# Final down projection split into two PSUM groups, with pre-scaled last weight rows and output stores on two DMA queues

A Trainium2 kernel in raw Bass, reviewed for correctness before it was run.

## The reference

~~~python
import numpy as np
import jax
import jax.numpy as jnp
def _softmax(x, axis=-1):
    return jax.nn.softmax(x, axis=axis)
def _gelu(x):
    return jax.nn.gelu(x, approximate=True)
def _silu(x):
    return jax.nn.silu(x)
def _sigmoid(x):
    return jax.nn.sigmoid(x)
def _layernorm(x, axis=-1, eps=1e-05):
    m = jnp.mean(x, axis=axis, keepdims=True)
    v = jnp.var(x, axis=axis, keepdims=True)
    return (x - m) / jnp.sqrt(v + eps)
def _scatter_add(tgt, idx, src, axis=0):
    return tgt.at[idx].add(src)
def _segment_sum(src, seg, n):
    return jax.ops.segment_sum(src, seg, n)
kernel_name = 'mk_audio_tower_d2_tok_audfeat2048_r4_244dca'
def setup_inputs(seed: int=0):
    np.random.seed(seed)
    _w = jnp.asarray
    def _rec_inputs():
        import jax
        import jax.numpy as jnp
        _rk = jax.random.key(seed)
        x = -0.000520686 + 1.00062 * jax.random.normal(jax.random.fold_in(_rk, 1), (64, 375, 1), jnp.float32)
        return x
    x = _rec_inputs()
    def _L0_tok_setup():
        import jax, jax.numpy as jnp
        import numpy as np
        PATCH_LEN = 128
        D_MODEL = 512
        BATCH = 128
        SEQ_LEN = 4096
        FEATURES = 1
        key = jax.random.key(seed)
        k1, k2, k3 = jax.random.split(key, 3)
        x = jax.random.normal(k1, (BATCH, SEQ_LEN, FEATURES), dtype=jnp.float32)
        W = jax.random.normal(k2, (D_MODEL, PATCH_LEN), dtype=jnp.float32) * (1.0 / np.sqrt(PATCH_LEN))
        b = jax.random.normal(k3, (D_MODEL,), dtype=jnp.float32) * 0.01
        return {'x': x, 'W': W, 'b': b}
    _L0_tok_all = _L0_tok_setup()
    _L0_tok_in = {k: v for k, v in _L0_tok_all.items() if k in ('W', 'b')}
    del _L0_tok_all
    def _L0_attn_setup():
        import jax, jax.numpy as jnp
        import numpy as np
        import math
        EPS = 1e-05
        N_HEAD = 16
        def act_quant(x):
            scale = 127.0 / jnp.clip(jnp.max(jnp.abs(x), axis=-1, keepdims=True), EPS)
            q = jnp.clip(jnp.round(x * scale), -128.0, 127.0) / scale
            return x + jax.lax.stop_gradient(q - x)
        def bit_linear(x, W):
            s = jnp.clip(jnp.mean(jnp.abs(W)), EPS)
            Wq = jnp.clip(jnp.round(W / s), -1.0, 1.0) * s
            Wq = W + jax.lax.stop_gradient(Wq - W)
            return x @ Wq.T
        key = jax.random.key(seed)
        ks = jax.random.split(key, 5)
        B, T, C = (2, 512, 512)
        x = jax.random.normal(ks[0], (B, T, C), dtype=jnp.float32)
        std = 1.0 / math.sqrt(C)
        Wq = jax.random.normal(ks[1], (C, C), dtype=jnp.float32) * std
        Wk = jax.random.normal(ks[2], (C, C), dtype=jnp.float32) * std
        Wv = jax.random.normal(ks[3], (C, C), dtype=jnp.float32) * std
        Wp = jax.random.normal(ks[4], (C, C), dtype=jnp.float32) * std
        return {'x': x, 'Wq': Wq, 'Wk': Wk, 'Wv': Wv, 'Wp': Wp}
    _L0_attn_all = _L0_attn_setup()
    _L0_attn_in = {k: v for k, v in _L0_attn_all.items() if k in ('Wq', 'Wk', 'Wv', 'Wp')}
    del _L0_attn_all
    def _L0_ffn_setup():
        import jax, jax.numpy as jnp
        import numpy as np
        B, T, D, F, E, K = (2, 256, 512, 192, 16, 2)
        key = jax.random.key(seed)
        k0, k1, k2, k3, k4 = jax.random.split(key, 5)
        scale = 0.02
        return {'x': jax.random.normal(k0, (B, T, D), dtype=jnp.float32), 'router_w': jax.random.normal(k1, (D, E), dtype=jnp.float32) * scale, 'gate_w': jax.random.normal(k2, (E, D, F), dtype=jnp.float32) * scale, 'up_w': jax.random.normal(k3, (E, D, F), dtype=jnp.float32) * scale, 'down_w': jax.random.normal(k4, (E, F, D), dtype=jnp.float32) * scale}
    _L0_ffn_all = _L0_ffn_setup()
    _L0_ffn_in = {k: v for k, v in _L0_ffn_all.items() if k in ('router_w', 'gate_w', 'up_w', 'down_w')}
    del _L0_ffn_all
    def _L1_attn_setup():
        import jax, jax.numpy as jnp
        import numpy as np
        EMBED_DIM = 512
        N_HEAD = 16
        N_KV_HEAD = 4
        HEAD_DIM = EMBED_DIM // N_HEAD
        GROUP = N_HEAD // N_KV_HEAD
        SCALE = HEAD_DIM ** (-0.5)
        B, T = (2, 512)
        key = jax.random.key(seed)
        ks = jax.random.split(key, 5)
        s = 0.02
        return {'x': jax.random.normal(ks[0], (B, T, EMBED_DIM), jnp.float32), 'Wq': jax.random.normal(ks[1], (EMBED_DIM, EMBED_DIM), jnp.float32) * s, 'Wk': jax.random.normal(ks[2], (EMBED_DIM, N_KV_HEAD * HEAD_DIM), jnp.float32) * s, 'Wv': jax.random.normal(ks[3], (EMBED_DIM, N_KV_HEAD * HEAD_DIM), jnp.float32) * s, 'Wo': jax.random.normal(ks[4], (EMBED_DIM, EMBED_DIM), jnp.float32) * s}
    _L1_attn_all = _L1_attn_setup()
    _L1_attn_in = {k: v for k, v in _L1_attn_all.items() if k in ('Wq', 'Wk', 'Wv', 'Wo')}
    del _L1_attn_all
    def _L1_ffn_setup():
        import jax, jax.numpy as jnp
        import numpy as np
        HIDDEN = 512
        INTER = 2048
        SCALE = 64.0
        def fwht(x):
            orig_shape = x.shape
            n = orig_shape[-1]
            x = x.reshape(-1, n)
            h = 1
            while h < n:
                x = x.reshape(-1, n // (2 * h), 2, h)
                a, b = (x[:, :, 0, :], x[:, :, 1, :])
                x = jnp.stack([a + b, a - b], axis=2).reshape(-1, n)
                h *= 2
            return (x / jnp.sqrt(jnp.asarray(n, x.dtype))).reshape(orig_shape)
        key = jax.random.key(seed)
        ks = jax.random.split(key, 8)
        inp = jax.random.normal(ks[0], (4, 512, HIDDEN), dtype=jnp.float32)
        SU_ug = jnp.where(jax.random.bernoulli(ks[1], 0.5, (HIDDEN,)), 1.0, -1.0).astype(jnp.float32)
        SU_dp = jnp.where(jax.random.bernoulli(ks[2], 0.5, (INTER,)), 1.0, -1.0).astype(jnp.float32)
        Wscale_ug = jax.random.uniform(ks[3], (2 * INTER,), jnp.float32, 0.5, 1.5)
        Wscale_dp = jax.random.uniform(ks[4], (HIDDEN,), jnp.float32, 0.5, 1.5)
        W_up = jax.random.normal(ks[5], (INTER, HIDDEN), dtype=jnp.float32) * 0.02
        W_gate = jax.random.normal(ks[6], (INTER, HIDDEN), dtype=jnp.float32) * 0.02
        W_down = jax.random.normal(ks[7], (HIDDEN, INTER), dtype=jnp.float32) * 0.02
        return {'input': inp, 'SU_ug': SU_ug, 'SU_dp': SU_dp, 'Wscale_ug': Wscale_ug, 'Wscale_dp': Wscale_dp, 'W_up': W_up, 'W_gate': W_gate, 'W_down': W_down}
    _L1_ffn_all = _L1_ffn_setup()
    _L1_ffn_in = {k: v for k, v in _L1_ffn_all.items() if k in ('SU_ug', 'SU_dp', 'Wscale_ug', 'Wscale_dp', 'W_up', 'W_gate', 'W_down')}
    del _L1_ffn_all
    return {'x': x, 'L0_tok_W': _L0_tok_in['W'], 'L0_tok_b': _L0_tok_in['b'], 'L0_attn_Wq': _L0_attn_in['Wq'], 'L0_attn_Wk': _L0_attn_in['Wk'], 'L0_attn_Wv': _L0_attn_in['Wv'], 'L0_attn_Wp': _L0_attn_in['Wp'], 'L0_ffn_router_w': _L0_ffn_in['router_w'], 'L0_ffn_gate_w': _L0_ffn_in['gate_w'], 'L0_ffn_up_w': _L0_ffn_in['up_w'], 'L0_ffn_down_w': _L0_ffn_in['down_w'], 'L1_attn_Wq': _L1_attn_in['Wq'], 'L1_attn_Wk': _L1_attn_in['Wk'], 'L1_attn_Wv': _L1_attn_in['Wv'], 'L1_attn_Wo': _L1_attn_in['Wo'], 'L1_ffn_SU_ug': _L1_ffn_in['SU_ug'], 'L1_ffn_SU_dp': _L1_ffn_in['SU_dp'], 'L1_ffn_Wscale_ug': _L1_ffn_in['Wscale_ug'], 'L1_ffn_Wscale_dp': _L1_ffn_in['Wscale_dp'], 'L1_ffn_W_up': _L1_ffn_in['W_up'], 'L1_ffn_W_gate': _L1_ffn_in['W_gate'], 'L1_ffn_W_down': _L1_ffn_in['W_down']}
def reference(x, L0_tok_W, L0_tok_b, L0_attn_Wq, L0_attn_Wk, L0_attn_Wv, L0_attn_Wp, L0_ffn_router_w, L0_ffn_gate_w, L0_ffn_up_w, L0_ffn_down_w, L1_attn_Wq, L1_attn_Wk, L1_attn_Wv, L1_attn_Wo, L1_ffn_SU_ug, L1_ffn_SU_dp, L1_ffn_Wscale_ug, L1_ffn_Wscale_dp, L1_ffn_W_up, L1_ffn_W_gate, L1_ffn_W_down):
    import jax
    import jax.numpy as jnp
    def _L0_tok_ref(x, W, b):
        import jax, jax.numpy as jnp
        import numpy as np
        PATCH_LEN = 128
        D_MODEL = 512
        BATCH = 128
        SEQ_LEN = 4096
        FEATURES = 1
        B, S, F = x.shape
        P = PATCH_LEN
        stride = P // 2
        starts = jnp.arange(0, S - P + 1, stride)
        idx = starts[:, None] + jnp.arange(P)
        patches = x[:, idx, :].reshape(B, starts.shape[0], P * F)
        patches = patches[:, :, :P]
        return jnp.einsum('bnp,dp->bnd', patches, W) + b
    def _L0_attn_ref(x, Wq, Wk, Wv, Wp):
        import jax, jax.numpy as jnp
        import numpy as np
        import math
        EPS = 1e-05
        N_HEAD = 16
        def act_quant(x):
            scale = 127.0 / jnp.clip(jnp.max(jnp.abs(x), axis=-1, keepdims=True), EPS)
            q = jnp.clip(jnp.round(x * scale), -128.0, 127.0) / scale
            return x + jax.lax.stop_gradient(q - x)
        def bit_linear(x, W):
            s = jnp.clip(jnp.mean(jnp.abs(W)), EPS)
            Wq = jnp.clip(jnp.round(W / s), -1.0, 1.0) * s
            Wq = W + jax.lax.stop_gradient(Wq - W)
            return x @ Wq.T
        B, T, C = x.shape
        H = N_HEAD
        D = C // H
        xq = act_quant(x)
        def heads(t):
            return t.reshape(B, T, H, D).transpose(0, 2, 1, 3)
        q = act_quant(heads(bit_linear(xq, Wq)))
        k = act_quant(heads(bit_linear(xq, Wk)))
        v = act_quant(heads(bit_linear(xq, Wv)))
        scores = jnp.einsum('bhtd,bhsd->bhts', q, k) * (1.0 / math.sqrt(D))
        w = act_quant(jax.nn.softmax(scores, axis=-1))
        y = act_quant(jnp.einsum('bhts,bhsd->bhtd', w, v))
        y = y.transpose(0, 2, 1, 3).reshape(B, T, C)
        y = act_quant(bit_linear(y, Wp))
        return y
    def _L0_ffn_ref(x, router_w, gate_w, up_w, down_w):
        import jax, jax.numpy as jnp
        import numpy as np
        B, T, D, F, E, K = (2, 256, 512, 192, 16, 2)
        scores = jnp.einsum('btd,de->bte', x, router_w).astype(jnp.float32)
        probs = jax.nn.softmax(scores, axis=-1)
        routing_weights, routing_idx = jax.lax.top_k(probs, K)
        routing_weights = routing_weights / jnp.sum(routing_weights, axis=-1, keepdims=True)
        routing_weights = routing_weights.astype(x.dtype)
        one_hot = jax.nn.one_hot(routing_idx, E, dtype=x.dtype)
        combine = jnp.einsum('btk,btke->bte', routing_weights, one_hot)
        g = jnp.einsum('btd,edf->ebtf', x, gate_w)
        u = jnp.einsum('btd,edf->ebtf', x, up_w)
        h = jax.nn.silu(g) * u
        expert_out = jnp.einsum('ebtf,efd->ebtd', h, down_w)
        out = jnp.einsum('ebtd,bte->btd', expert_out, combine)
        return out
    def _L1_attn_ref(x, Wq, Wk, Wv, Wo):
        import jax, jax.numpy as jnp
        import numpy as np
        EMBED_DIM = 512
        N_HEAD = 16
        N_KV_HEAD = 4
        HEAD_DIM = EMBED_DIM // N_HEAD
        GROUP = N_HEAD // N_KV_HEAD
        SCALE = HEAD_DIM ** (-0.5)
        B, T = (2, 512)
        Bq, Tq, C = x.shape
        q = (x @ Wq).reshape(Bq, Tq, N_HEAD, HEAD_DIM).transpose(0, 2, 1, 3)
        k = (x @ Wk).reshape(Bq, Tq, N_KV_HEAD, HEAD_DIM).transpose(0, 2, 1, 3)
        v = (x @ Wv).reshape(Bq, Tq, N_KV_HEAD, HEAD_DIM).transpose(0, 2, 1, 3)
        k = jnp.repeat(k, GROUP, axis=1)
        v = jnp.repeat(v, GROUP, axis=1)
        scores = jnp.einsum('bhqd,bhkd->bhqk', q, k) * SCALE
        causal = jnp.tril(jnp.ones((Tq, Tq), dtype=bool))
        scores = jnp.where(causal[None, None], scores, jnp.finfo(scores.dtype).min)
        probs = jax.nn.softmax(scores, axis=-1)
        atten = jnp.einsum('bhqk,bhkd->bhqd', probs, v)
        atten = atten.transpose(0, 2, 1, 3).reshape(Bq, Tq, C)
        out = atten @ Wo
        return out
    def _L1_ffn_ref(input, SU_ug, SU_dp, Wscale_ug, Wscale_dp, W_up, W_gate, W_down):
        import jax, jax.numpy as jnp
        import numpy as np
        HIDDEN = 512
        INTER = 2048
        SCALE = 64.0
        def fwht(x):
            orig_shape = x.shape
            n = orig_shape[-1]
            x = x.reshape(-1, n)
            h = 1
            while h < n:
                x = x.reshape(-1, n // (2 * h), 2, h)
                a, b = (x[:, :, 0, :], x[:, :, 1, :])
                x = jnp.stack([a + b, a - b], axis=2).reshape(-1, n)
                h *= 2
            return (x / jnp.sqrt(jnp.asarray(n, x.dtype))).reshape(orig_shape)
        n = SU_ug.shape[0]
        x = input.reshape(-1, n)
        x = fwht(x * SU_ug) / SCALE
        x_up = x @ W_up.T * (Wscale_ug[:INTER] * SCALE)
        x_gate = x @ W_gate.T * (Wscale_ug[INTER:] * SCALE)
        x = jax.nn.silu(x_gate) * x_up
        x = fwht(x * SU_dp) / SCALE
        x = x @ W_down.T * (Wscale_dp * SCALE)
        return x.reshape(input.shape)
    h = _L0_tok_ref(x, L0_tok_W, L0_tok_b)
    h = h + _L0_attn_ref(_layernorm(h, axis=-1), L0_attn_Wq, L0_attn_Wk, L0_attn_Wv, L0_attn_Wp)
    h = h + _L0_ffn_ref(_layernorm(h, axis=-1), L0_ffn_router_w, L0_ffn_gate_w, L0_ffn_up_w, L0_ffn_down_w)
    h = h + _L1_attn_ref(_layernorm(h, axis=-1), L1_attn_Wq, L1_attn_Wk, L1_attn_Wv, L1_attn_Wo)
    h = h + _L1_ffn_ref(_layernorm(h, axis=-1), L1_ffn_SU_ug, L1_ffn_SU_dp, L1_ffn_Wscale_ug, L1_ffn_Wscale_dp, L1_ffn_W_up, L1_ffn_W_gate, L1_ffn_W_down)
    return h
_drawn_inputs = setup_inputs
def setup_inputs(seed=0):
    import zlib
    import numpy as np
    out = dict(_drawn_inputs(seed))
    spreads = {}
    factors = {'L0_tok_b': 4.865,
     'L0_ffn_router_w': 2.884,
     'L0_ffn_gate_w': 2.741,
     'L0_ffn_up_w': 2.699,
     'L0_ffn_down_w': 2.697,
     'L1_attn_Wq': 3.617,
     'L1_attn_Wk': 3.624}
    for name, (base, spread) in spreads.items():
        noise = np.random.default_rng([zlib.crc32(name.encode()), seed]).standard_normal(out[name].shape)
        drawn = base * np.exp(spread * noise) if base else spread * noise
        out[name] = jnp.asarray(drawn.astype(out[name].dtype))
    for name, factor in factors.items():
        out[name] = (out[name] * factor).astype(out[name].dtype)
    return out
~~~

## The kernel before

This version passed the check below.

Parts that the change does not touch are left out, as marked.

~~~python
from contextlib import ExitStack
import concourse.bass as bass
from concourse import mybir
F32, F32R, BF16 = mybir.dt.float32, mybir.dt.float32r, mybir.dt.bfloat16
I8, I16 = mybir.dt.int8, mybir.dt.int16
ALU = mybir.AluOpType
ACT = mybir.ActivationFunctionType
AX = mybir.AxisListType.X
P = 128
TILES = 2
TOK = TILES * P
T = 4
C = 512
KC = C // P
HALF = P // 2
H, D = 16, 32
KV = 4
GRP = H // KV
QKV1 = C + 2 * KV * D
E, F = 16, 192
GU = 2 * F
MAIN = 2 * P
REST = GU - MAIN
UNITS = 3 * E // 2
PAIRS = E // 2
MOE_F32 = 4 * KC * GU + 2 * 3 * C
I = 2048
FC = I // P
FCH = KC * 2 * P
LN_EPS, Q_EPS = 1e-5, 1e-5
MAGIC = 12582912.0
FMAX = 3.4028234663852886e38
K_ID, K_H, K_REP, K_MASK, K_MNEG, K_REV = 0, 128, 256, 768, 832, 896
K_COLS = 912
class Order:
# ... lines 36 to 41 left out
    def settle(self, tile=None):
        self.eng.wait_ge(self.sem, self.n if tile is None else self.of[tile])
def tower(nc, patches, tok_w, tok_b, att_w, router, moe_gu, moe_dn, l1_w, vec_cols, ws_dp, ffn_w,
          down_w, consts, out):
    with ExitStack() as ctx:
        def sb(name, shape, dt=F32, scope=ctx):
            return scope.enter_context(nc.sbuf_tensor(f"s_{name}", shape, dt))
        def sem(name):
            return ctx.enter_context(nc.semaphore(name))
        bank = [ctx.enter_context(nc.psum_tensor(f"bank{i}", [P, 512], F32)) for i in range(8)]
# ... lines 52 to 57 left out
        with ExitStack() as tail_scope:
            w1_hi = sb("w1_hi", [P, KC, QKV1], F32R, tail_scope)
            w1_lo = sb("w1_lo", [P, KC, QKV1], F32R, tail_scope)
        sb("tail", [P, FC * FCH - MOE_F32])
        big_raw = sb("big_raw", [P, 4 * KC * C])
        with ExitStack() as raw_scope:
            wd_hi = sb("wd_hi", [P, 4, C], F32R, raw_scope)
            wd_lo = sb("wd_lo", [P, 4, C], F32R, raw_scope)
            half_rotated = sb("half_rotated", [P, 4, TOK], F32, raw_scope)
        with ExitStack() as raw_scope:
# ... lines 68 to 76 left out
        swap_f = sb("swap_f", [P, P])
        wsdp = sb("wsdp", [P, C])
        con = sb("con", [P, K_REP])
        ident = con[:, K_ID:K_ID + P]
# ... lines 81 to 84 left out
        had = sb("had", [P, P], F32R)
        cols = sb("cols", [P, KC + 3 * FC])
        su_c = cols[:, 0:KC]
        sudp_c, wsu_c, wsg_c = (cols[:, KC + n * FC:KC + (n + 1) * FC] for n in range(3))
        stats = sb("stats", [P, TILES, 6])
        mv = sb("mv", [P, TILES, 2])
# ... lines 91 to 102 left out
        ld_ffn = [sem(f"ld_ffn{g}") for g in range(4)]
        stored = sem("stored")
        dve_ord, act_ord = sem("dve_ord"), sem("act_ord")
        con_ready, pool_con = sem("con_ready"), sem("pool_con")
        emb_done, var_ready, rstd_ready, h_kept = sem("emb_done"), sem("var_ready"), sem("rstd_ready"), sem("h_kept")
        half_ready, side_done = sem("half_ready"), sem("side_done")
        abs_done, tot_done, tern_ready = sem("abs_done"), sem("tot_done"), sem("tern_ready")
# ... lines 110 to 114 left out
        tern_done, seen_ready, qk_done = sem("tern_done"), sem("seen_ready"), sem("qk_done")
        qx_ready, qxt_done, qxt_ready, qkv0_done = sem("qx_ready"), sem("qxt_done"), sem("qxt_ready"), sem("qkv0_done")
        scl_done = sem("scl_done")
        arg_ready, exp_done = sem("arg_ready"), sem("exp_done")
        xn_ready, xnt_done, xt_hi_ready, xt_ready = sem("xn_ready"), sem("xnt_done"), sem("xt_hi_ready"), sem("xt_ready")
        proj_done = sem("proj_done")
        rw_ready, rw_hi_ready = sem("rw_ready"), sem("rw_hi_ready")
        guh_ready, resth_ready, gu_ready = sem("guh_ready"), sem("resth_ready"), sem("gu_ready")
        dnh_ready, dn_ready, dn_chunk, dn_done = sem("dnh_ready"), sem("dn_ready"), sem("dn_chunk"), sem("dn_done")
        gu_done, silu_done, mul_done, scaled_done = sem("gu_done"), sem("silu_done"), sem("mul_done"), sem("scaled_done")
        ht_done, hth_ready, h_ready, fold_done = sem("ht_done"), sem("hth_ready"), sem("h_ready"), sem("fold_done")
        w1h_ready, w1_ready = sem("w1h_ready"), sem("w1_ready")
        qkv1_done, q1_ready, kv1_ready = sem("qkv1_done"), sem("q1_ready"), sem("kv1_ready")
        swap1_done, val_ready = sem("swap1_done"), sem("val_ready")
        xf_done, xfh_ready, xf_ready = sem("xf_done"), sem("xfh_ready"), sem("xf_ready")
        su_done, su_ready, diag_ready = sem("su_done"), sem("su_ready"), sem("diag_ready")
        fwh_ready, fw_ready, fg_done, fu_done = sem("fwh_ready"), sem("fw_ready"), sem("fg_done"), sem("fu_done")
        fsilu, fglu = sem("fsilu"), sem("fglu")
        turn_done, turned, hd_read = sem("turn_done"), sem("turned"), sem("hd_read")
        u_raw, u_hi, u_ready, wdh_ready, wd_ready, down_done = sem("u_raw"), sem("u_hi"), sem("u_ready"), sem("wdh_ready"), sem("wd_ready"), sem("down_done")
        out_ready, pe_wake = sem("out_ready"), sem("pe_wake")
        h_ready0 = sem("h_ready0")
        o1h_ready, o1_ready = sem("o1h_ready"), sem("o1_ready")
        XT_BANK = (1, 2, 1, 2, 1)
        TURNS = (0, 1, 4, 5, 8, 9, 12, 13, 10, 14, 11, 15, 2, 6, 3, 7)
        TURN_BANK = (3, 7, 5, 3, 7, 3, 7, 3, 5, 1, 5, 1, 5, 0, 4, 0)
        TURNS_FIRST = 8
        UNIT = [(e, t) for p in range(PAIRS - 1) for e in (2 * p, 2 * p + 1) for t in range(TILES)] \
            + [(e, t) for t in range(TILES) for e in (E - 2, E - 1)]
        UNIT_BANK = (1, 5, 3, 2)
        DN_AT = (0, 2, 1)
        WARM, GAP, FILL = (18, 24), 20, 7
        UP_HALF = 0.5 + 2.0 ** -24
        A, B, L, M = {}, {}, {}, {}
        with ExitStack() as s:
            B["w_hi"] = [sb(f"w_hi{j}", [P, KC, GU + (0 if j else E)], F32R, s) for j in range(2)]
            B["w_lo"] = [sb(f"w_lo{j}", [P, KC, GU + (0 if j else E)], F32R, s) for j in range(2)]
            with ExitStack() as s2:
                A["patches"] = sb("patches", [P, TOK], F32, s2)
                A["tok_w"] = sb("tok_w", [P, C], F32, s2)
                A["tern_p"] = sb("tern_p", [P, KC, C], F32R, s2)
                A["side"] = [sb(f"side{j}", [P, KC, C], BF16, s2) for j in range(3, 5)]
                A["asum"] = sb("asum", [P, 4], F32, s2)
# ... lines 158 to 161 left out
                A["z"] = sb("z0", [P, TILES, C], F32, s2)
                A["by_pos"] = A["z"][:, 0, 0:TOK]
                A["qx"] = sb("qx", [P, TILES, C], BF16, s2)
                A["qxt"] = sb("qxt", [P, TILES, KC, P], BF16, s2)
# ... lines 166 to 211 left out
        att_raw = [big_raw[:, m * KC * C:(m + 1) * KC * C].rearrange("p (k n) -> p k n", k=KC) for m in range(4)]
        down_raw = big_raw[:, :].rearrange("p (f n) -> p f n", f=FC)
        qkv1_raw = l1_raw[:, 0:KC * QKV1].rearrange("p (k n) -> p k n", k=KC)
        o1_raw = l1_raw[:, KC * QKV1:].rearrange("p (k n) -> p k n", k=KC)
# ... lines 216 to 222 left out
        def side_of(m, n):
            at = 2 * m + n if m < 3 else n
            if at < 5:
                return (sides + A["side"])[at][:]
# ... lines 227 to 242 left out
        def value_bank(t, k):
            return bank[2] if k >= 2 else tb(t, 2)
        def unit_bank(i):
            return bank[UNIT_BANK[i % 4]]
# ... lines 247 to 251 left out
        def ht_count(p, t, last=True):
            return 2 * p + t + 1 + (1 if (p, t) == (PAIRS - 1, 1) and last else 0)
        def ht_bank(p, t, c):
            return bank[3] if (p, t, c) == (PAIRS - 1, 1, 0) else bank[6 + t]
        def every_other(ap, i):
            return ap[:].rearrange("p (a b) n -> p a b n", a=2)[:, :, i]
        def half_of(ap, i):
            return ap[:, 2 * i:2 * i + 2, :]
        def u_count(c):
            return c // 2 + 1
        def wd_of(f):
            if f < 8:
                return (f,) if f < 4 else ()
            q = f // 4 - 1
            return ((), (4 * q,), (4 * q + 1,), (4 * q + 2,) if f == FC - 1 else (4 * q + 2, 4 * q + 3))[f % 4]
        key16 = prod0[:].rearrange("p t s c -> p (t s c)").bitcast(I16)
        prod16 = key16[:, 0:TILES * T * C].rearrange("p (t a c n) -> p t a c n", t=TILES, a=TILES, c=2)
        fold16 = key16[:, TILES * T * C:TILES * T * (C + C // 2)].rearrange("p (g d) -> p g d", d=D // 2)
        def heads(ap):
            return ap.rearrange("p (h d) -> p h d", h=H)
        def over_d(ap):
            return ap.unsqueeze(2).to_broadcast([P, H, D])
        def over_s(ap):
            return ap.unsqueeze(2).to_broadcast([P, TILES, T, H])
        block = ctx.enter_context(nc.Block())
        def tb(t, n):
            return bank[4 * t + n]
        def tern_bank(k):
            return bank[(0, 4, 2, 6)[k]]
        @block.sync
        def _(sp):
            def down_part(g):
                at = slice(4 * g * C, 4 * (g + 1) * C)
                sp.dma_start(big_raw[:, at], down_w[:, at]).then_inc(ld_down[g], 16)
            sp.dma_start(bias_row[:], tok_b).then_inc(ld_bias, 16)
            sp.dma_start(A["patches"][:], patches).then_inc(ld_in, 16)
            sp.dma_start(A["tok_w"][:], tok_w).then_inc(ld_tok, 16)
            for m in range(4):
                if m == 2:
                    sp.dma_start(con[:], consts[:, 0:K_REP]).then_inc(ld_con, 16)
                sp.dma_start(big_raw[:, m * KC * C:(m + 1) * KC * C], att_w[m]).then_inc(ld_att[m], 16)
            sp.dma_start(cols[:], vec_cols).then_inc(ld_small, 16)
            sp.dma_start(router_raw[:], router).then_inc(ld_small, 16)
            sp.dma_start(rev[:], consts[:, K_REV:K_REV + E]).then_inc(ld_rev, 16)
            for e in range(2):
                sp.dma_start(moe_gu_raw(e), moe_gu[e]).then_inc(ld_gu[e], 16)
            for n, (ready, moved) in enumerate(((k16_ready, k_swapped), (v16_ready, v_swapped))):
                sp.wait_ge(ready, TILES)
                x, y = A["qkv"][1 + n], A["swapped"][n]
                sp.dma_start(y[0:HALF], x[HALF:P]).then_inc(moved, 16)
                sp.dma_start(y[HALF:P], x[0:HALF]).then_inc(moved, 16)
                if n == 0:
                    sp.wait_ge(side_done, 6)
                    for g in range(3):
                        down_part(g)
            sp.dma_start(moe_dn_raw(0), moe_dn[0]).then_inc(ld_dn[0], 16)
            for e in range(2, 4):
                sp.dma_start(moe_gu_raw(e), moe_gu[e]).then_inc(ld_gu[e], 16)
            sp.dma_start(moe_dn_raw(1), moe_dn[1]).then_inc(ld_dn[1], 16)
            sp.dma_start(wsdp[:], ws_dp.to_broadcast([P, C])).then_inc(ld_small, 16)
            sp.wait_ge(side_done, 8)
            down_part(3)
            sp.dma_start(l1_raw[:], l1_w).then_inc(ld_l1, 16)
            for p in range(2, PAIRS):
                for e in (2 * p, 2 * p + 1):
                    sp.wait_ge(gu_ready, e - 3)
                    sp.dma_start(moe_gu_raw(e), moe_gu[e]).then_inc(ld_gu[e % 4], 16)
                sp.wait_ge(dn_ready, p - 1)
                sp.dma_start(moe_dn_raw(p), moe_dn[p]).then_inc(ld_dn[p % 2], 16)
            sp.wait_ge(gu_ready, E)
            sp.wait_ge(dn_ready, PAIRS + 2)
            for g in range(4):
                if g == 2:
                    sp.wait_ge(qkv1_done, 2 * TILES)
                sp.dma_start(ffn_raw[:, 4 * g * FCH:4 * (g + 1) * FCH], ffn_w[g]).then_inc(ld_ffn[g], 16)
            by_pos = out.rearrange("t (b s) c -> s (t b) c", s=T)
            for t in range(TILES):
                sp.wait_ge(out_ready, t + 1)
                for j in range(2):
                    sp.dma_start(by_pos[2 * t + j], h[j * HALF:(j + 1) * HALF, t, :]).then_inc(stored, 16)
            sp.wait_ge(stored, 16 * T)
        @block.gpsimd
        def _(pool):
            def rsqrt(n):
                for t in range(TILES):
                    pool.wait_ge(var_ready, TILES * n + t + 1)
                    pool.tensor_tensor(rstd[:, t:t + 1], vare[:, t:t + 1], neg_half[:], ALU.pow).then_inc(rstd_ready, 1)
            pool.memset(neg_half[:], -0.5).then_inc(pool_con, 1)
            pool.memset(onesf[:], 1.0).then_inc(con_ready, 1)
            pool.wait_ge(pool_con, 1)
            rsqrt(0)
            pool.wait_ge(ld_con, 16)
            pool.tensor_copy(ident_b[:], ident).then_inc(con_ready, 1)
            pool.tensor_copy(had[:], con[:, K_H:K_H + P]).then_inc(con_ready, 1)
            for j in range(2):
                pool.tensor_copy(swap_f[:, j * HALF:(j + 1) * HALF], ident[:, (1 - j) * HALF:(2 - j) * HALF]
                                 ).then_inc(con_ready, 1)
            pool.wait_ge(rw_hi_ready, 1)
            pool.tensor_tensor(router_part("w_lo"), router_raw[:], router_part("w_hi").bitcast(F32), ALU.subtract).then_inc(rw_ready, 1)
            rsqrt(1)
            rsqrt(2)
            rsqrt(3)
        @block.scalar
        def _(act):
# ... lines 356 to 377 left out
            def turned_back(i):
                act.wait_ge(turn_done, i + 1)
                act.copy(down_raw[:, TURNS[i], :], bank[TURN_BANK[i]][:]).then_inc(turned, 1)
            def main_high(e):
                act.wait_ge(ld_gu[e % 4], 16 * (e // 4 + 1))
# ... lines 383 to 425 left out
            def dn_high(p):
                act.wait_ge(ld_dn[p % 2], 16 * (p // 2 + 1))
                act.wait_ge(*((dn_done, 2 * p) if p else (proj_done, TILES)))
                act.copy(B["dn_hi"][:], moe_dn_raw(p)).then_inc(dnh_ready, 1)
            def last_dn_high(c):
                p = PAIRS - 1
                act.wait_ge(ld_dn[p % 2], 16 * (p // 2 + 1))
                act.wait_ge(*((dn_chunk, c + 1) if c < 2 else (dn_done, 2 * p)))
                act.copy(B["dn_hi"][:, DN_AT[c], :], moe_dn_raw(p)[:, DN_AT[c], :]).then_inc(dnh_ready, 1)
            def gate_silu(i):
# ... lines 436 to 475 left out
            for p in range(2, PAIRS - 1):
# ... lines 477 to 484 left out
                if p < 2 + KC:
                    w1_high(p - 2)
                else:
                    act.wait_ge(w1_ready, KC)
                    act.copy(half_of(L["o_hi"], 0), half_of(o1_raw, 0)).then_inc(o1h_ready, 1)
# ... lines 490 to 532 left out
            act.wait_ge(proj_done, 3)
            act.copy(h[:, 0, :], tb(0, 3)[:]).then_inc(h_kept, 1)
            exp(3, L["sc"][:, 2, 1, 0:4], L["sc"][:, 3, 1, 0:4])
            turned_back(11)
# ... lines 537 to 546 left out
            high_half(9, bank[2], 1)
            scaled_identity(0)
            act.wait_ge(xnt_done, 10)
            act.copy(xt_hi[:, :, 0:P], bank[1][:].rearrange("p (k n) -> p k n", k=KC)).then_inc(xt_hi_ready, 1)
            turned_back(13)
            scaled_identity(1)
            turned_back(14)
            high_half(11, bank[5], 0)
            high_half(12, bank[3], 1)
            turned_back(15)
            for n in range(2):
                act.wait_ge(xf_done, n + 1)
                act.activation(M["xf_hi"][:, 2 * n:2 * n + 2, :], tb(n, 2)[:].rearrange("p (k n) -> p k n", k=2),
                               ACT.Copy, scale=float(C) ** -0.5).then_inc(xfh_ready, 1)
            act.wait_ge(xn_ready, 8)
            act.copy(h[:, 1, :], tb(1, 3)[:]).then_inc(h_kept, 1)
            def wd_high(c):
                if c == 0:
                    act.wait_ge(fold_done, 1)
                if c >= 4:
                    act.wait_ge(down_done, c - 3)
                act.copy(wd_hi[:, c % 4, :], down_raw[:, c, :]).then_inc(wdh_ready, 1)
            def u_high(g):
                if g >= 2:
                    act.wait_ge(down_done, 4 * (g - 1))
                for i in range(2):
                    act.wait_ge(u_raw, 2 * g + i + 1)
                    act.copy(half_of(M["u_hi"][g % 2], i), half_of(M["u"], i)).then_inc(u_hi, 1)
            for f in range(FC):
                j = f % 2
                act.wait_ge(fg_done, f + 1)
                act.activation(M["silu"][j][:], tb(j, 0)[:, 0:TOK], ACT.Silu, scale=wsg_c[:, f:f + 1]
                               ).then_inc(fsilu, 1)
                if f + 2 < FC:
                    f_high(f + 2)
                if f >= 4 and f % 4 == 2:
                    u_high(f // 4 - 1)
                for c in wd_of(f):
                    wd_high(c)
            wd_high(FC - 5)
            wd_high(FC - 4)
            u_high(FC // 4 - 1)
            for c in range(FC - 3, FC):
                wd_high(c)
        @block.tensor
        def _(pe):
            def transposes(n, src, t):
                pe.wait_ge(xn_ready, n + 1)
                for k in range(KC):
                    last = pe.transpose(tb(t, XT_BANK[n // 2])[:, k * P:(k + 1) * P], src[:, t, k * P:(k + 1) * P], ident)
                last.then_inc(xnt_done, 1)
            def split_products(dst, x, w_hi, w_lo, first=True, last=True):
                x_hi, x_lo = x
                pe.matmul(dst, x_hi, w_hi, start=first, stop=False)
                pe.matmul(dst, x_hi, w_lo, start=False, stop=False)
                return pe.matmul(dst, x_lo, w_hi, start=False, stop=last)
            def high_products(dst, t, w_hi, w_lo, first=True):
                for k in range(KC):
                    pe.matmul(dst, xt(k, t)[0], w_hi(k), start=(first and k == 0), stop=False)
                    pe.matmul(dst, xt(k, t)[0], w_lo(k), start=False, stop=False)
            def low_products(dst, t, w_hi):
                for k in range(KC):
                    last = pe.matmul(dst, xt(k, t)[1], w_hi(k), start=False, stop=(k == KC - 1))
                return last
            def xt(k, t):
                return xt_hi[:, k, t * P:(t + 1) * P], xt_lo[:, k, t * P:(t + 1) * P]
# ... lines 613 to 623 left out
            def turn(i):
# ... lines 625 to 628 left out
                if earlier:
                    pe.wait_ge(turned, earlier[-1] + 1)
                pe.matmul(bank[TURN_BANK[i]][:], con[:, K_H:K_H + P], down_raw[:, TURNS[i], :], start=True, stop=True
                          ).then_inc(turn_done, 1)
            pe.wait_ge(con_ready, 1)
# ... lines 634 to 639 left out
            for t in range(TILES):
                pe.matmul(tb(t, 0)[:], A["by_pos"][:, t * P:(t + 1) * P], A["tok_w"][:], start=True, stop=True
                          ).then_inc(emb_done, 1)
            def weight_total(m, dst):
# ... lines 644 to 703 left out
            for t in range(TILES):
                pe.wait_ge(turned, t + 1)
                for c in range(2):
                    pe.wait_ge(val0_ready, 2 * t + c + 1)
# ... lines 708 to 758 left out
            def dn(p, t, a=0, b=3):
# ... lines 760 to 770 left out
                if b == 3:
                    last.then_inc(dn_done, 1)
            pe.wait_ge(h_ready0, TILES)
            pe.wait_ge(rw_ready, 1)
            pe.wait_ge(resth_ready, 1)
# ... lines 776 to 788 left out
            unit_products(1, 1, False, True)
            pe.wait_ge(turned, TURNS_FIRST)
            unit(2)
            unit(3)
# ... lines 793 to 843 left out
            queries_high(0)
            pe.wait_ge(turned, 9)
            transposes(5, L["xn"], 1)
            queries_low(0)
# ... lines 848 to 892 left out
            def lane_transform(j, x, first):
# ... lines 894 to 896 left out
                return last
            pe.wait_ge(turned, 12)
            scaled_transposes(0, range(KC), bank[1])
            for i in range(13, 16):
                turn(i)
            pe.wait_ge(turned, 13)
            pe.wait_ge(h_kept, 1)
            scaled_transposes(1, (0, 1), bank[5])
            scaled_transposes(1, (2, 3), bank[3])
# ... lines 906 to 912 left out
            def ffn_gu(f):
                j = f % 2
                pe.wait_ge(fw_ready, f + 1)
                if f >= 2:
                    pe.wait_ge(fsilu, f - 1)
                    pe.wait_ge(fglu, f - 1)
                else:
                    pe.wait_ge(turned, FC - f)
                def by_high(n, k):
                    for w in ("w_hi", "w_lo"):
                        pe.matmul(tb(j, n)[:, 0:TOK], M[w][j][:, k, n * P:(n + 1) * P], M["xf_hi"][:, k, :],
                                  start=(w == "w_hi" and k == 0), stop=False)
                if f == 0:
                    for part in range(2):
                        pe.wait_ge(xfh_ready, part + 1)
                        for n in range(2):
                            for k in (2 * part, 2 * part + 1):
                                by_high(n, k)
                else:
                    for n in range(2):
                        for k in range(KC):
                            by_high(n, k)
                for n, done in ((0, fg_done), (1, fu_done)):
                    for k in range(KC):
                        if f == 0 and n == 0 and k % 2 == 0:
                            pe.wait_ge(xf_ready, k // 2 + 1)
                        last = pe.matmul(tb(j, n)[:, 0:TOK], M["w_hi"][j][:, k, n * P:(n + 1) * P], M["xf_lo"][:, k, :],
                                         start=False, stop=(k == KC - 1))
                    last.then_inc(done, 1)
            def down_tile(c, t):
                x = tuple(M[n][c // 4 % 2][:, c % 4, t * P:(t + 1) * P] for n in ("u_hi", "u_lo"))
                return split_products(tb(t, 2)[:], x, wd_hi[:, c % 4, :], wd_lo[:, c % 4, :], c == 0, c == FC - 1)
            def down(c):
                pe.wait_ge(wd_ready, c + 1)
                pe.wait_ge(u_ready, u_count(c))
                for t in range(TILES):
                    last = down_tile(c, t)
                last.then_inc(down_done, 1)
            for f in range(FC):
                ffn_gu(f)
                if f >= 7:
                    down(f - 7)
            for c in range(9, FC - 4):
                down(c)
            for t in range(TILES):
                for c in range(FC - 4, FC):
                    if t == 0:
                        pe.wait_ge(wd_ready, c + 1)
                        pe.wait_ge(u_ready, u_count(c))
                    last = down_tile(c, t)
                last.then_inc(down_done, 1)
        @block.vector
        def _(dve):
            o = Order(dve, dve_ord)
            def moments(t, src=None):
                o.settle(t)
                o.mark(dve.bn_stats(stats[:, t, :], h[:, t, :] if src is None else src), t)
                o.settle(t)
                o.mark(dve.bn_aggr(mv[:, t, :], stats[:, t, :]), t)
                o.settle(t)
                dve.tensor_scalar(vare[:, t:t + 1], mv[:, t, 1:2], LN_EPS, None, ALU.add).then_inc(var_ready, 1)
            def normalised(n, t, xn, src=None):
                dve.wait_ge(rstd_ready, TILES * n + t + 1)
                return dve.tensor_scalar(xn[:, t, :], h[:, t, :] if src is None else src, mv[:, t, 0:1], rstd[:, t:t + 1],
                                         ALU.subtract, ALU.mult)
            def centred(t, src):
                o.settle(t)
                o.mark(dve.scalar_tensor_tensor(M["xn"][:, t, :], src, mv[:, t, 0:1], su_row[:], ALU.subtract, ALU.mult), t)
            def across_chunks(t):
                xn, y = M["xn"], M["y"]
                half = C // 2
                o.settle(t)
                o.mark(dve.tensor_tensor(y[:, 0:half], xn[:, t, 0:half], xn[:, t, half:C], ALU.add), t)
                o.mark(dve.tensor_tensor(y[:, half:C], xn[:, t, 0:half], xn[:, t, half:C], ALU.subtract), t)
                o.settle(t)
                even, odd = (y[:].rearrange("p (a b n) -> p a b n", a=2, b=2)[:, :, i] for i in range(2))
                to = xn[:, t, :].rearrange("p (a b n) -> p a b n", a=2, b=2)
                o.mark(dve.tensor_tensor(to[:, :, 0], even, odd, ALU.add), t)
                o.mark(dve.tensor_tensor(to[:, :, 1], even, odd, ALU.subtract), t)
                o.settle(t)
                dve.sem_inc(xn_ready, 1)
            def rounded(dst, src):
                return dve.tensor_scalar(dst, src, MAGIC, -MAGIC, ALU.add, ALU.add)
            def xt_low(n):
                t = n % TILES
# ... lines 998 to 1009 left out
            for j, (keep, off) in enumerate(((0.0, -FMAX), (1.0, 0.0))):
                dve.memset(seen01[j * HALF:(j + 1) * HALF, 0:1], keep).then_inc(seen_ready, 1)
                dve.memset(seen01[j * HALF:(j + 1) * HALF, 1:2], off).then_inc(seen_ready, 1)
            dve.wait_ge(ld_in, 16)
            dve.tensor_copy(A["by_pos"].rearrange("p (i b) -> p i b", i=T),
                            A["patches"][:].rearrange("p (b i) -> p i b", i=T)).then_inc(by_pos_ready, 1)
            dve.wait_ge(bias_ready, 1)
            def embedded(t):
                dve.wait_ge(emb_done, t + 1)
                o.mark(dve.tensor_tensor(h[:, t, :], tb(t, 0)[:], bias[:], ALU.add), t)
            def token_scale(t):
                o.settle(t)
# ... lines 1022 to 1026 left out
            def token_round(t):
                o.settle(t)
                o.mark(dve.tensor_scalar(z[:, t, :], A["xn"][:, t, :], am[:, 2, t:t + 1], MAGIC, ALU.mult, ALU.add), t)
                o.settle(t)
                dve.tensor_scalar(A["qx"][:, t, :], z[:, t, :], -MAGIC, None, ALU.add).then_inc(qx_ready, 1)
            def transposed_out(t):
                dve.wait_ge(qxt_done, t + 1)
# ... lines 1034 to 1117 left out
            two = prod16.rearrange("p t a c (h d) -> p (t a c h) d", h=H)
            dve.tensor_tensor(fold16, two[:, :, 0:D // 2], two[:, :, D // 2:D], ALU.add).then_inc(qk_done, 1)
            dve.wait_ge(qk_done, 3)
            o.mark(dve.tensor_reduce(sc[:, 0].rearrange("p t s h -> p (t s h)"), fold16, AX, ALU.add))
# ... lines 1122 to 1141 left out
            for t in range(TILES):
                for c, vals in enumerate((v16, A["swapped"][1])):
                    dve.wait_ge(*((v_swapped, 32) if c else (v16_ready, TILES)))
                    w = sc[:, 3, t].rearrange("p (a c) h -> p a c h", c=2)[:, :, c, :].unsqueeze(3).to_broadcast([P, TILES, H, D])
                    dve.tensor_tensor(prod[:, t].rearrange("p (a c) (h d) -> p a c h d", c=2, h=H)[:, :, c],
# ... lines 1147 to 1169 left out
            for t in range(TILES):
# ... lines 1171 to 1186 left out
                dve.scalar_tensor_tensor(h[:, t, :], q16[:, t, :], m[:, 3], h[:, t, :], ALU.mult, ALU.add
                                         ).then_inc(h_ready0, 1)
                dve.wait_ge(h_ready0, t + 1)
                moments(t)
            xt_low(2)
# ... lines 1192 to 1280 left out
            def fold_step(n):
                g, step = 4 * (n // 9), n % 9
                s0, s1, s2, s3 = fold_of(g)
                if n == 0:
                    for part in ld_down:
                        dve.wait_ge(part, 16)
                    dve.wait_ge(turned, TURNS_FIRST)
                to, a, b, op = ((fold, s0, s2, ALU.add), (s2, s0, s2, ALU.subtract),
                                (s0, s1, s3, ALU.add), (s3, s1, s3, ALU.subtract),
# ... lines 1290 to 1408 left out
            def weighted_values(t):
                for s in range(2 * t + 2):
                    w = sc[:, 1, t, s, :].rearrange("p (g r) -> p g r", g=KV).unsqueeze(3).to_broadcast([P, KV, GRP, D])
                    ins = dve.tensor_tensor(grouped(prod[:, t, s, :]), keys_of(t, s, 1), w, ALU.mult)
                    if s < 2:
                        ins.then_inc(val_ready, 1)
                    else:
                        o.mark(ins, t)
                if t == 1:
                    o.settle(t)
                    dve.tensor_tensor(prod[:, t, 2, :], prod[:, t, 2, :], prod[:, t, 3, :], ALU.add).then_inc(val_ready, 1)
            dve.wait_ge(seen_ready, 4)
            products(0)
# ... lines 1422 to 1427 left out
            def low_half(count, src, half):
                dve.wait_ge(xt_hi_ready, count)
                dve.tensor_tensor(half_of(xt_lo, half)[:, :, P:TOK],
                                  src[:, half * 2 * P:(half + 1) * 2 * P].rearrange("p (k n) -> p k n", k=2),
                                  half_of(xt_hi, half)[:, :, P:TOK].bitcast(F32), ALU.subtract).then_inc(xt_ready, 1)
            dve.wait_ge(h_kept, 1)
            moments(0)
            dve.wait_ge(xnt_done, 9)
# ... lines 1436 to 1457 left out
            def within_pairs(g):
                dve.wait_ge(fglu, 4 * g + 4)
                even, odd = M["h"][g % 2][:, 0:4:2, :], M["h"][g % 2][:, 1:4:2, :]
                o.mark(dve.tensor_tensor(half_rotated[:, 0:2], even, odd, ALU.add))
                dve.tensor_tensor(half_rotated[:, 2:4], even, odd, ALU.subtract).then_inc(hd_read, 1)
            def across_pairs(g):
                o.settle()
                dve.wait_ge(hd_read, g + 1)
                if g >= 1:
                    dve.wait_ge(u_ready, 2 * g)
                for i, op in enumerate((ALU.add, ALU.subtract)):
                    dve.tensor_tensor(half_of(M["u"], i), every_other(half_rotated, 0), every_other(half_rotated, 1),
                                      op).then_inc(u_raw, 1)
# ... lines 1471 to 1473 left out
                    dve.tensor_tensor(half_of(M["u_lo"][g % 2], i), half_of(M["u"], i),
                                      half_of(M["u_hi"][g % 2], i).bitcast(F32), ALU.subtract).then_inc(u_ready, 1)
            def wd_low(c):
                dve.wait_ge(wdh_ready, c + 1)
                dve.tensor_tensor(wd_lo[:, c % 4, :], down_raw[:, c, :], wd_hi[:, c % 4, :].bitcast(F32),
                                  ALU.subtract).then_inc(wd_ready, 1)
            o.settle()
            for f in range(FC):
                j = f % 2
                dve.wait_ge(fsilu, f + 1)
                dve.wait_ge(fu_done, f + 1)
                if f >= 8:
                    dve.wait_ge(hd_read, f // 4 - 1)
                dve.scalar_tensor_tensor(M["h"][f // 4 % 2][:, f % 4, :], tb(j, 1)[:, 0:TOK], wsu_c[:, f:f + 1], M["silu"][j][:],
                                         ALU.mult, ALU.mult).then_inc(fglu, 1)
                if f + 2 < FC:
                    f_low(f + 2)
                if f >= 4 and f % 4 < 3:
                    (within_pairs, across_pairs, u_low)[f % 4](f // 4 - 1)
                for c in wd_of(f):
                    wd_low(c)
            within_pairs(FC // 4 - 1)
            wd_low(FC - 5)
            across_pairs(FC // 4 - 1)
            wd_low(FC - 4)
            u_low(FC // 4 - 1)
            for c in range(FC - 3, FC):
                wd_low(c)
            for t in range(TILES):
                dve.wait_ge(down_done, FC - 4 + t + 1)
                if t == 1:
                    dve.wait_ge(h_kept, 2)
                y = M["u"][:, 2 * t:2 * t + 2, :].rearrange("p a n -> p (a n)")
                o.mark(dve.tensor_tensor(y, tb(t, 2)[:], wsdp[:], ALU.mult), t)
                o.settle(t)
                dve.tensor_tensor(h[:, t, :], y, h[:, t, :], ALU.add).then_inc(out_ready, 1)
            dve.wait_ge(out_ready, TILES)
def _tables(np):
    i = np.arange(P)
    con = np.zeros((P, K_COLS), np.float32)
    con[:, K_ID:K_ID + P] = np.eye(P)
    bits = np.array([[bin(a & b).count("1") for b in range(P)] for a in range(P)])
    con[:, K_H:K_H + P] = 1 - 2 * (bits % 2)
    for s in range(T):
        con[:, K_REP + s * P:K_REP + (s + 1) * P] = (i[:, None] // T == i[None, :] // T) & (i[:, None] % T == s)
        seen = (s <= i % T)[:, None].astype(np.float32)
        con[:, K_MASK + s * H:K_MASK + (s + 1) * H] = seen
        con[:, K_MNEG + s * H:K_MNEG + (s + 1) * H] = np.where(seen > 0, 0.0, -FMAX)
    con[:, K_REV:K_REV + E] = E - np.arange(E)
    return con
def kernel(**inputs):
    import numpy as np
    import concourse.bacc as bacc
    from concourse.bass_utils import run_bass_kernel_spmd
    a = {n: np.asarray(v) for n, v in inputs.items()}
    x = a["x"][:, :, 0]
    def chunked(w):
# ... lines 1531 to 1554 left out
    arrays["ws_dp"] = a["L1_ffn_Wscale_dp"][None, :]
    gate, up = (chunked(a[f"L1_ffn_{n}"].T).reshape(P, KC, FC, P) for n in ("W_gate", "W_up"))
    arrays["ffn_w"] = np.stack([gate, up], 3).reshape(P, KC, 4, FC // 4, 2 * P).transpose(2, 0, 3, 1, 4).reshape(4, P, -1)
    arrays["down_w"] = chunked(a["L1_ffn_W_down"].T).reshape(P, -1)
    arrays["consts"] = _tables(np)
    arrays = {n: np.ascontiguousarray(v) for n, v in arrays.items()}
    nc = bacc.Bacc("TRN2", target_bir_lowering=False, num_devices=1)
    args = {n: nc.dram_tensor(n, v.shape, mybir.dt.from_np(v.dtype), kind="ExternalInput").ap()
            for n, v in arrays.items()}
    out = nc.dram_tensor("out", (TILES, P, C), F32, kind="ExternalOutput").ap()
# ... lines 1565 to 1568 left out
~~~

## The change

The change shortens the tail after the last down-projection matmul. Chunks 0–11 accumulate in `tb(t, 2)`, and are scaled by `wsdp` and added to `h` while the tensor engine works on chunks 12–15 in `tb(t, 3)`. The weight rows of those last four chunks are multiplied by `wsdp` ahead of time, in idle vector slots at `SCALED_AT`, so only one add per tile remains at the end. The output stores are shared between the sync and scalar queues, and `down(7)` moves behind the last gate/up product.

~~~diff
--- before.py
+++ after.py
@@ -132,9 +132,10 @@
         fsilu, fglu = sem("fsilu"), sem("fglu")
         turn_done, turned, hd_read = sem("turn_done"), sem("turned"), sem("hd_read")
         u_raw, u_hi, u_ready, wdh_ready, wd_ready, down_done = sem("u_raw"), sem("u_hi"), sem("u_ready"), sem("wdh_ready"), sem("wd_ready"), sem("down_done")
         out_ready, pe_wake = sem("out_ready"), sem("pe_wake")
-        h_ready0 = sem("h_ready0")
+        h_ready0, rows_scaled = sem("h_ready0"), sem("rows_scaled")
+        SCALED_AT = (7, 8, 11, 12)
         o1h_ready, o1_ready = sem("o1h_ready"), sem("o1_ready")
         XT_BANK = (1, 2, 1, 2, 1)
         TURNS = (0, 1, 4, 5, 8, 9, 12, 13, 10, 14, 11, 15, 2, 6, 3, 7)
         TURN_BANK = (3, 7, 5, 3, 7, 3, 7, 3, 5, 1, 5, 1, 5, 0, 4, 0)
@@ -272,8 +273,9 @@
         def over_d(ap):
             return ap.unsqueeze(2).to_broadcast([P, H, D])
         def over_s(ap):
             return ap.unsqueeze(2).to_broadcast([P, TILES, T, H])
+        by_pos = out.rearrange("t (b s) c -> s (t b) c", s=T)
         block = ctx.enter_context(nc.Block())
         def tb(t, n):
             return bank[4 * t + n]
         def tern_bank(k):
@@ -323,13 +325,11 @@
             for g in range(4):
                 if g == 2:
                     sp.wait_ge(qkv1_done, 2 * TILES)
                 sp.dma_start(ffn_raw[:, 4 * g * FCH:4 * (g + 1) * FCH], ffn_w[g]).then_inc(ld_ffn[g], 16)
-            by_pos = out.rearrange("t (b s) c -> s (t b) c", s=T)
             for t in range(TILES):
                 sp.wait_ge(out_ready, t + 1)
-                for j in range(2):
-                    sp.dma_start(by_pos[2 * t + j], h[j * HALF:(j + 1) * HALF, t, :]).then_inc(stored, 16)
+                sp.dma_start(by_pos[2 * t], h[0:HALF, t, :]).then_inc(stored, 16)
             sp.wait_ge(stored, 16 * T)
         @block.gpsimd
         def _(pool):
             def rsqrt(n):
@@ -564,8 +564,10 @@
                 if c == 0:
                     act.wait_ge(fold_done, 1)
                 if c >= 4:
                     act.wait_ge(down_done, c - 3)
+                if c >= FC - 4:
+                    act.wait_ge(rows_scaled, c - FC + 5)
                 act.copy(wd_hi[:, c % 4, :], down_raw[:, c, :]).then_inc(wdh_ready, 1)
             def u_high(g):
                 if g >= 2:
                     act.wait_ge(down_done, 4 * (g - 1))
@@ -587,8 +589,12 @@
             wd_high(FC - 4)
             u_high(FC // 4 - 1)
             for c in range(FC - 3, FC):
                 wd_high(c)
+            for t in range(TILES):
+                act.wait_ge(out_ready, t + 1)
+                act.dma_start(by_pos[2 * t + 1], h[HALF:P, t, :]).then_inc(stored, 16)
+            act.wait_ge(stored, 16 * T)
         @block.tensor
         def _(pe):
             def transposes(n, src, t):
                 pe.wait_ge(xn_ready, n + 1)
@@ -940,21 +946,23 @@
                                          start=False, stop=(k == KC - 1))
                     last.then_inc(done, 1)
             def down_tile(c, t):
                 x = tuple(M[n][c // 4 % 2][:, c % 4, t * P:(t + 1) * P] for n in ("u_hi", "u_lo"))
-                return split_products(tb(t, 2)[:], x, wd_hi[:, c % 4, :], wd_lo[:, c % 4, :], c == 0, c == FC - 1)
+                return split_products(tb(t, 2 if c < FC - 4 else 3)[:], x, wd_hi[:, c % 4, :], wd_lo[:, c % 4, :],
+                                      c in (0, FC - 4), c in (FC - 5, FC - 1))
             def down(c):
                 pe.wait_ge(wd_ready, c + 1)
                 pe.wait_ge(u_ready, u_count(c))
                 for t in range(TILES):
                     last = down_tile(c, t)
                 last.then_inc(down_done, 1)
             for f in range(FC):
                 ffn_gu(f)
-                if f >= 7:
+                if 7 <= f < FC - 2:
                     down(f - 7)
-            for c in range(9, FC - 4):
+            for c in range(7, FC - 4):
                 down(c)
+            pe.wait_ge(h_kept, 2)
             for t in range(TILES):
                 for c in range(FC - 4, FC):
                     if t == 0:
                         pe.wait_ge(wd_ready, c + 1)
@@ -1491,23 +1499,33 @@
                 if f >= 4 and f % 4 < 3:
                     (within_pairs, across_pairs, u_low)[f % 4](f // 4 - 1)
                 for c in wd_of(f):
                     wd_low(c)
+                if f in SCALED_AT:
+                    row = down_raw[:, FC - 4 + SCALED_AT.index(f), :]
+                    if f == SCALED_AT[0]:
+                        dve.wait_ge(turned, FC)
+                    dve.tensor_tensor(row, row, wsdp[:], ALU.mult).then_inc(rows_scaled, 1)
             within_pairs(FC // 4 - 1)
             wd_low(FC - 5)
             across_pairs(FC // 4 - 1)
             wd_low(FC - 4)
             u_low(FC // 4 - 1)
             for c in range(FC - 3, FC):
                 wd_low(c)
+            dve.wait_ge(down_done, FC - 4)
+            dve.wait_ge(h_kept, 2)
+            for t in range(TILES):
+                y = M["u"][:, 2 * t:2 * t + 2, :].rearrange("p a n -> p (a n)")
+                o.mark(dve.tensor_tensor(y, tb(t, 2)[:], wsdp[:], ALU.mult), t)
+            for t in range(TILES):
+                y = M["u"][:, 2 * t:2 * t + 2, :].rearrange("p a n -> p (a n)")
+                o.settle(t)
+                o.mark(dve.tensor_tensor(h[:, t, :], y, h[:, t, :], ALU.add), t)
             for t in range(TILES):
                 dve.wait_ge(down_done, FC - 4 + t + 1)
-                if t == 1:
-                    dve.wait_ge(h_kept, 2)
-                y = M["u"][:, 2 * t:2 * t + 2, :].rearrange("p a n -> p (a n)")
-                o.mark(dve.tensor_tensor(y, tb(t, 2)[:], wsdp[:], ALU.mult), t)
-                o.settle(t)
-                dve.tensor_tensor(h[:, t, :], y, h[:, t, :], ALU.add).then_inc(out_ready, 1)
+                o.settle(t)
+                dve.tensor_tensor(h[:, t, :], tb(t, 3)[:], h[:, t, :], ALU.add).then_inc(out_ready, 1)
             dve.wait_ge(out_ready, TILES)
 def _tables(np):
     i = np.arange(P)
     con = np.zeros((P, K_COLS), np.float32)
~~~

## The check

The check is the build for the chip, then a run in the instruction-level simulator with its race detector on. The run must end, and the outputs must be finite and agree with the reference within bounds. The ways it can end:

A. it passes
B. a data race: two accesses to the same memory (SBUF, PSUM or DRAM) that nothing orders, a PSUM bank conflict among them
C. a semaphore race: a wait that different increments can meet, or an increment or clear that is not ordered with a wait and can change what the wait sees
D. deadlock or hang: instructions wait on each other for ever, whether the build finds the cycle, the simulator stops, or the run times out
E. NaN or inf turns up in an output or on the way
F. wrong values: finite, but they differ from the reference by more than the check allows
G. a read of memory that was never written or still holds another tile's data, or an access out of bounds
H. the build refuses the kernel: no space, an operand or instruction that the hardware rules do not allow, or a check of the builder such as low-precision accumulation
I. the chip stops the program with an error

## The review, before the run

**`M["u"]` reused as `y` (least trusted).**
- Before, `y` was written after `down_done >= 13`. The tensor engine signals that only after `pe.wait_ge(u_ready, u_count(c))` for c = 12..15, so up to `u_ready` 8. The old wait therefore ordered the two `u_low(3)` reads of `M["u"]` before the write.
- Now the write follows `dve.wait_ge(down_done, FC - 4)`, which is 12. `down(11)` waits only `u_count(11)` = 6, which is the end of `u_low(2)`.
- `u_low(3)` raises `u_ready` to 7 and 8. It reads `half_of(M["u"], i)`, and `y` for t = i overwrites exactly that half.
- Scalar reads of `M["u"]` are closed if the elided head of `u_low` waits on `u_hi`, as its structure implies.
- The vector engine's own reads have no closing wait. After `u_low(3)` come `wd_low(13..15)`, which wait on `wdh_ready`. The scalar side of that needs `down_done` up to 12 and `rows_scaled`, never `u_ready` 7 or 8. `h_kept` is older, and the first `o.settle` comes after both `y` writes.
- So this is a write-after-read on one engine without a semaphore. The unchanged code guards the same pair: `across_pairs` has `dve.wait_ge(u_ready, 2 * g)` before it writes `M["u"]`, and its only purpose is the earlier `u_low` reads. `M["h"]` gets the same treatment with `hd_read`.
- In-order hardware would very likely give the right values. A detector that orders instructions only through semaphores would report it.

**Banks 3 and 7.** They held the residual. `pe.wait_ge(h_kept, 2)` follows the scalar copies out. The tile 1 copy waits `xn_ready >= 8`, after the vector reads of that tile. Bank 3 also held `scaled_transposes(1, (2, 3), bank[3])`; its readers produce `xt`, which the tensor engine needs before `xf`. Gate/up uses banks 0, 1, 4 and 5. Safe.

**Accumulation groups.** `c in (0, FC - 4)` starts and `c in (FC - 5, FC - 1)` stops, one group per bank. The early `y` reads banks 2 and 6 while banks 3 and 7 are written. No bank is shared.

**Scaled rows.** f = 7, 8, 11, 12 scale rows 12..15. `dve.wait_ge(turned, FC)` orders them after all 16 turned rows. Earlier folds are covered by `o.settle()` before the loop or by the turn chain. The scalar engine waits `c - FC + 5` = 1..4 against four increments. `wd_low` reads a scaled row only after `wdh_ready`, so that read is ordered through the scalar engine. `wsdp` had no wait beside its old use, so its load must have been ordered earlier.

**Deadlock.**
- Inside the loop the tensor engine now runs `down(0..6)`.
- The scalar engine's deepest need inside the loop is `wd_high(10)` at f = 15, with `down_done >= 7`. `down(6)` after f = 13 supplies it.
- `wd_high(11)` needs 8, from `down(7)` after `ffn_gu(15)`, whose waits (`fsilu`, `fglu` 14) are met.
- `u_high(3)` needs 8 and `wd_high(15)` needs 12. All are reachable.
- `down_done` ends at 12 + 2 = 14, matching waits 13 and 14.

**h.** The early add waits `h_kept` 2. `o.settle(t)` stands between `y` and the first add, and between the first and second add. `out_ready` rises only on the second add.

**Stores.** Two DMAs from each of two queues give 4 × 16 = 64, the full `16 * T` that both engines wait for. The halves of `h` and the `by_pos` rows are disjoint and indexed as before. A plain DMA from the scalar queue is allowed.

**Numerics.** `wsdp` scales output columns, so scaling the weights first is algebraically the same. The hi/lo split is taken after scaling, so precision is kept.

Chances: A 0.38, B 0.52, C 0.02, D 0.02, E 0.01, F 0.02, G 0.01, H 0.02, I 0.00.
Forecast: B

## The result

The version failed with a data race.

~~~text
RaceCondition: Single-core race (core 0)
WRITE(s_u) without proper synchronization with prior op READ(s_u) which is DVE instruction #405, but this WRITE is only synchronized with DVE instructions through #403.
Prior Instruction I-3308 : DVE TensorTensor wait:S[u_hi]>=7 out=[dt.float32r@s_u_lo1_set:[[1024, 128], [1, 512]]] in=[dt.float32@s_u_set:[[1024, 128], [1, 512]], dt.float32@s_u_hi1_set:[[1024, 128], [1, 512]]] op=AluOpType.subtract  update:S[u_ready]++1
Current Instruction I-3319 : DVE TensorTensor wait:S[h_kept]>=2 out=[dt.float32@s_u_set:[[1024, 128], [1, 512]]] in=[dt.float32@bank2_set:[[512, 128], [1, 512]], dt.float32@s_wsdp_set:[[512, 128], [1, 512]]] op=AluOpType.mult  update:S[dve_ord]++1
~~~

## The repair

A later version passed the same check. Against the failing version:

~~~diff
--- before.py
+++ after.py
@@ -1508,18 +1508,19 @@
             within_pairs(FC // 4 - 1)
             wd_low(FC - 5)
             across_pairs(FC // 4 - 1)
             wd_low(FC - 4)
             u_low(FC // 4 - 1)
             for c in range(FC - 3, FC):
                 wd_low(c)
             dve.wait_ge(down_done, FC - 4)
             dve.wait_ge(h_kept, 2)
+            dve.wait_ge(u_ready, FC // 2)
             for t in range(TILES):
                 y = M["u"][:, 2 * t:2 * t + 2, :].rearrange("p a n -> p (a n)")
                 o.mark(dve.tensor_tensor(y, tb(t, 2)[:], wsdp[:], ALU.mult), t)
             for t in range(TILES):
                 y = M["u"][:, 2 * t:2 * t + 2, :].rearrange("p a n -> p (a n)")
                 o.settle(t)
                 o.mark(dve.tensor_tensor(h[:, t, :], y, h[:, t, :], ALU.add), t)
             for t in range(TILES):
                 dve.wait_ge(down_done, FC - 4 + t + 1)
~~~

## Why

**The buffer.** `M["u"]` holds the rotated activations before they are split into high and low parts. `u_low(3)`, called as `u_low(FC // 4 - 1)`, reads it half by half in `dve.tensor_tensor(half_of(M["u_lo"][g % 2], i), half_of(M["u"], i),`. Each of its two instructions raises `u_ready`. The tail then uses the same bytes as scratch: `y = M["u"][:, 2 * t:2 * t + 2, :]` for tile t is half i = t.

**Before the change.** The write of `y` came after `dve.wait_ge(down_done, FC - 4 + t + 1)`, which is 13 for t = 0. The tensor engine raises `down_done` to 13 only after all four tail chunks of tile 0. It enters those through `pe.wait_ge(u_ready, u_count(c))`. `u_count` gives 7, 7, 8, 8 for c = 12 to 15, so 13 implied `u_ready` 8. Both reads by `u_low(3)` were thus ordered before the write, by way of another engine.

**After the change.** The early scaling waits for `dve.wait_ge(down_done, FC - 4)`, which is 12. The twelfth increment comes from `down(11)`, which needs only `u_count(11)` = 6. The reads that raise `u_ready` to 7 and 8 are outside that chain. No other wait brings them in:
- `wd_low(13)` to `wd_low(15)` wait for `wdh_ready`, whose producers do not wait for `u_ready` 7 or 8.
- `h_kept` comes from copies made before the feed-forward loop.
- `o.settle` would not help even if moved up, because `u_low` reports to `u_ready`, and neither it nor any vector instruction between it and the write is marked in `o`.

**The message.** The prior read has `wait:S[u_hi]>=7` and writes `s_u_lo1_set`. That is `u_low(3)` with i = 0, since 2·3 + 0 + 1 = 7 and 3 % 2 = 1. The current write takes `bank2_set` and `s_wsdp_set`, so it is the t = 0 scaling.

The bound `#403` fits a count of vector compute instructions. Backwards from #405, `wd_low(12)` is #404 and the second instruction of `across_pairs(3)` is #403. The vector engine learns that #403 has finished through `u_hi` 8, because `u_high(3)` waits for `u_raw` 8. Before the write, nothing tells it about #404 or #405.

**The repair.** The only added line is `dve.wait_ge(u_ready, FC // 2)`, which waits for 8. `u_ready` rises by 2 in each of four `u_low` calls, so 8 needs all eight increments. One wait therefore covers both halves before both `y` writes. This is a cure: it restores the ordering that `down_done` 13 used to carry. That version passed the whole check.

**Left unchanged.** The move of the last four chunks to `tb(t, 3)`, the `rows_scaled` pre-scaling, the later `down(7)`, and the split stores were all left unchanged by the repair.

**Not settled.** The tool names only the t = 0 pair. That t = 1 was equally open follows from the code. Whether the failing version's values would have been right, and whether the added wait costs time, is not run.

## On a chip

Probably only the checker objects: the Trainium skill (PSUM page, "PSUM — Partial Sum Buffer") describes the vector engine's queue as strict FIFO, and four vector instructions stand between each read and the write to its half. The skill's page "VectorE: DVE Perf Modes" measures stale data for an unguarded read after a write by consecutive instructions on one engine, not for a write after a read, so nothing shown proves the order safe.

## The review in hindsight

The forecast was right and named the exact pair. The deciding step was to compare what the two `down_done` values imply: 13 carried `u_ready` 8, while "`down(11)` waits only `u_count(11)` = 6". It then went through every later wait on the vector engine and found none that reached `u_low(3)`. It also pointed to `dve.wait_ge(u_ready, 2 * g)` in `across_pairs` as the same hazard guarded in unchanged code, which is strong evidence of what the detector demands.

The review guessed that the head of `u_low` waits on `u_hi`; the tool's `wait:S[u_hi]>=7` confirms it.

One step was weak, though it did not affect the outcome. For `wsdp` it argued that the load "must have been ordered earlier" because the old use had no wait beside it. The old use stood at the very end, while the new one is at f = 7, so an ordering that sufficed for the old place need not suffice for the new. The repaired version's pass shows that it does.

## What to carry to other kernels

When a write is moved earlier by lowering the semaphore value it waits for, list everything the old value implied through other engines, not only the data it was named for. A scratch buffer borrowed from an earlier stage needs its first write ordered, directly or through another engine, after every read of that stage, and this should be checked even when reader and writer are on one engine. Here the race detector did not accept program order on the vector engine, and with a wait on the reader's own semaphore at its full count the version passed the check.
